# A change to a kernel

A Trainium2 kernel in raw Bass. Each change is traced through the code before it is run; then its result is given, and at the end why.

## The inputs

The reference program's inputs, by name, type and shape:

~~~text
L0_attn_x: float32 [16, 1024, 256]
L0_attn_Wq: float32 [128, 128]
L0_attn_Wk: float32 [128, 128]
L0_attn_Wv: float32 [128, 128]
L0_attn_Wo: float32 [256, 128]
L0_attn_bo: float32 [256]
L0_ffn_cn_w1: float32 [256, 256]
L0_ffn_cn_b1: float32 [256]
L0_ffn_cn_w2: float32 [256, 128]
L0_ffn_cn_b2: float32 [128]
L0_ffn_cn_w3: float32 [128, 64]
L0_ffn_cn_b3: float32 [64]
L0_ffn_cn_w4: float32 [64, 1]
L0_ffn_cn_b4: float32 [1]
L0_ffn_gc_w1: float32 [256, 128]
L0_ffn_gc_b1: float32 [128]
L0_ffn_gc_w2: float32 [128, 64]
L0_ffn_gc_b2: float32 [64]
L0_ffn_gc_w3: float32 [64, 1]
L0_ffn_gc_b3: float32 [1]
L0_ffn_adaptive_range: float32 [1]
~~~

## The kernel

This version passes the check below. Parts that the changes do not touch are left out, as marked.

~~~python
from contextlib import ExitStack
import concourse.bass as bass
from concourse import mybir
F32 = mybir.dt.float32
BF16 = mybir.dt.bfloat16
ACT = mybir.ActivationFunctionType
ALU = mybir.AluOpType
AX = mybir.AxisListType
P = 128
BANK = 512
EPS = 1e-5
TWO_ONES = 1.0 + 16256 * 2.0 ** -23
TERMS = [(0, 0), (0, 1), (0, 2), (1, 0), (1, 1), (2, 0)]
class Queue:
    def __init__(self):
        self.items, self.seen, self.last = [], {}, None
    def wait(self, *marks):
        for mark in marks:
            if mark is None:
                continue
            sem, value = mark
            if self.seen.get(id(sem), 0) < value:
                self.seen[id(sem)] = value
                self.items.append(lambda e, s=sem.sem, v=value: e.wait_ge(s, v))
    def do(self, emit, sem=None, by=1):
        if sem is None:
            self.items.append(emit)
            return None
        sem.value += by
        self.items.append(lambda e: emit(e).then_inc(sem.sem, by))
        self.last = (sem, sem.value)
        return self.last
# ... lines 33 to 35 left out
def attention_ffn_program(nc, a):
    N, S, E = a["x"].shape
    D = E // 2
    H = 16
    DH = D // H
    HP = H // 2
    NT = S // P
    NH = S // BANK
    TPH = BANK // P
    NG = H // 4
    ROWS = DH * len(TERMS)
    MROWS = 3
# ... lines 48 to 50 left out
    out_dram = a["out"].rearrange("n (p t) e -> n p t e", p=P)
    with ExitStack() as ctx:
        def sb(name, shape, dt=F32):
            return ctx.enter_context(nc.sbuf_tensor(name, shape, dt))
        def counter(name):
            return Counter(ctx.enter_context(nc.semaphore(name)))
        scoresT_ps = ctx.enter_context(nc.psum_tensor("scoresT_ps", [P, 4 * BANK], F32))
        max_ps = ctx.enter_context(nc.psum_tensor("max_ps", [P, 2 * BANK], F32))
        heads_ps = ctx.enter_context(nc.psum_tensor("heads_ps", [P, BANK], F32))
        misc_ps = ctx.enter_context(nc.psum_tensor("misc_ps", [P, BANK], F32))
        XS = 2
        x_in = sb("x_in", [P, NT, E])
        x_sb = sb("x_sb", [P, XS, NT, E])
        q_rows = sb("q_rows", [P, 2, HP, S], BF16)
        k_rows = sb("k_rows", [P, 2, HP, S], BF16)
        q_pad = sb("q_pad", [P, 2, 2, 2, BANK], BF16)
        q_pad_max = sb("q_pad_max", [P, 2, 2, BANK], BF16)
        v_sb = sb("v_sb", [P, 2, NT, H, DH + 2])
        NP = 2
        p_sb = sb("p_sb", [P, NP, 4, BANK])
        couple = sb("couple", [P, 4, BANK])
        headsT = sb("headsT", [P, NH, NG, BANK])
        parts = sb("parts", [P, 2, 3, S], BF16)
        tok = sb("tok", [P, NT, D])
        feat = sb("feat", [P, S])
        y_sb = sb("y_sb", [P, NT, E])
        y_flat = y_sb[:, :, :].rearrange("p t e -> p (t e)")
        proj_sb = [y_flat[:, 0:BANK], y_flat[:, BANK:2 * BANK]]
        rest_sb = [y_flat[:, 2 * BANK:3 * BANK], y_flat[:, 3 * BANK:4 * BANK]]
        state = sb("state", [P, 2, S])
        wq, wk, wv = sb("wq", [P, D]), sb("wk", [P, D]), sb("wv", [P, D])
        wo = sb("wo", [P, E])
        bo = sb("bo", [P, E])
        w1, w2, w3 = sb("w1", [P, 2, E]), sb("w2", [P, 2, D]), sb("w3", [P, D // 2])
        g1, g2 = sb("g1", [P, 2, D]), sb("g2", [P, D // 2])
        b1, b2, b3 = sb("b1", [P, 2]), sb("b2", [P, 1]), sb("b3", [D // 2, 1])
        gb1, gb2 = sb("gb1", [P, 1]), sb("gb2", [D // 2, 1])
        w4, g3 = sb("w4", [D // 2, 1]), sb("g3", [D // 2, 1])
        w4_all, g3_all = sb("w4_all", [D // 2, P]), sb("g3_all", [D // 2, P])
        b4, gb3, ar = sb("b4", [P, 1]), sb("gb3", [P, 1]), sb("ar", [P, 1])
        b4_half, gb3_half = sb("b4_half", [P, 1]), sb("gb3_half", [P, 1])
        ones = sb("ones", [D // 2, P])
        ident = sb("ident", [P, P])
        sign = sb("sign", [P, 1])
        tenth = sb("tenth", [P, 1])
        ar_token = sb("ar_token", [P, 1])
        ar_global = sb("ar_global", [P, 1])
        shift = sb("shift", [P, 1])
        MU = 2 * 2 * TPH
        max_parts = sb("max_parts", [P, 2, 2, MU])
        max_all = sb("max_all", [P, MU])
        max_rest = sb("max_rest", [P, MU])
        max_split = sb("max_split", [P, 2 * 2, MROWS, TPH], BF16)
        neg_rows = sb("neg_rows", [MROWS * MU, P], BF16)
        ident_bf = sb("ident_bf", [P, P], BF16)
        stats = sb("stats", [P, NT, 6])
        moments = sb("moments", [P, NT, 2])
        rstd = sb("rstd", [P, NT])
        offset = sb("offset", [P, NT])
        minus_half = sb("minus_half", [P, NT])
        recip = sb("recip", [P, H])
        sums = sb("sums", [P, 2, NH])
        mean_g = sb("mean_g", [P, 2])
        hg1, hg2, tg = sb("hg1", [P, 1]), sb("hg2", [D // 2, 1]), sb("tg", [P, 1])
        c_w = counter("weights_loaded")
# ... lines 116 to 122 stand in the diff
        c_st = counter("scoresT_done")
        c_pv = counter("pv_done")
        c_mm = counter("max_scores_done")
        c_mi = counter("misc_mm_done")
        c_ff = counter("ffn_mm_done")
        c_exp = counter("exp_done")
        c_act = counter("act_misc_done")
        c_red = counter("max_taken")
        c_dve = counter("dve_misc_done")
        c_pool = counter("pool_done")
        c_pad = counter("q_padded")
        pe, act, dve, pool, sp = Queue(), Queue(), Queue(), Queue(), Queue()
        def load(dst, src):
            return sp.do(lambda e: e.dma_start(dst, src), c_w, 16)
        def load_x_in(b, *free):
            sp.wait(*free)
            loaded_in[b] = sp.do(lambda e: e.dma_start(x_in[:, :, :], x_dram[b]), c_xin, 16)
        def load_x(b):
            slot = b % XS
            if b >= XS:
                sp.wait(stored[b - XS])
            loaded[b] = sp.do(lambda e: e.dma_start(x_sb[:, slot, :, :], x_dram[b]), c_x[slot], 16)
        loaded_in, loaded, stored = {}, {}, {}
# ... lines 146 to 155 left out
        load(g1[:, :, :], a["g1"].rearrange("(k p) n -> p k n", p=P))
        load(g2[:, :], a["g2"])
# ... lines 158 to 161 left out
        load(b3[:, :], a["b3"].rearrange("(p k) -> p k", k=1))
        load(gb1[:, :], a["gb1"].rearrange("(p k) -> p k", k=1))
        load(gb2[:, :], a["gb2"].rearrange("(p k) -> p k", k=1))
        load(b4[:, :], a["b4"].partition_broadcast(P))
        load(gb3[:, :], a["gb3"].partition_broadcast(P))
        weights = load(ar[:, :], a["ar"].partition_broadcast(P))
        m = pool.do(lambda e: e.memset(ident[:, :], 0.0), c_set_p)
        pool.wait(m)
        ident_set = pool.do(lambda e: e.affine_select(
            out=ident[:, :], in_=ident[:, :], compare_op=ALU.not_equal, fill=1.0, base=0,
            pattern=[[-1, P]], channel_multiplier=1), c_set_p)
        pool.wait(ident_set)
        pool.do(lambda e: e.tensor_copy(ident_bf[:, :], ident[:, :]), c_set_p)
        m = pool.do(lambda e: e.memset(minus_half[:, :], -0.5), c_set_p)
        m = pool.do(lambda e: e.memset(v_sb[:, :, :, :, DH:DH + 1], 1.0), c_set_p)
        ones_rows = lambda side: k_rows[64 * side + 32:64 * side + 64, :, :, :].rearrange(
            "p s h n -> p (s h n)").bitcast(F32)
        pool.wait(m)
        rows_set = pool.do(lambda e: e.memset(ones_rows(0), TWO_ONES), c_set_p)
# ... lines 181 to 196 stand in the diff
            dve.do(lambda e: e.tensor_scalar(gb3_half[:, :], gb3[:, :], 0.5, None, ALU.mult))
            dve.do(lambda e: e.tensor_scalar(tenth[:, :], sign[:, :], 0.1, None, ALU.mult))
            dve.do(lambda e: e.tensor_scalar(ar_token[:, :], sign[:, :], ar[:, 0:1], 0.3, ALU.mult, ALU.mult))
            derived = dve.do(lambda e: e.tensor_scalar(ar_global[:, :], sign[:, :], ar[:, 0:1], 0.7,
                                                       ALU.mult, ALU.mult), c_set)
            heads_free[0] = derived
# ... lines 203 to 210 stand in the diff
        v_ready, v_read = {}, {}
        main_end = {}
# ... lines 213 to 251 stand in the diff
            ready = yield from normalize(lambda t: tok[:, t, :], lambda t: x_in[:, t, 0:D], ready, st["tok"])
            if b + 1 < N:
# ... lines 254 to 278 stand in the diff
                    st["proj"][h] = m
                    yield from pause(3)
                    dve.wait(m)
                    m = dve.do(lambda e, mid=mid, rest=rest: e.tensor_copy(mid, rest), c_dve)
                    pool.wait(m)
                    st["rest"][h] = parts_ready = pool.do(
                        lambda e, mid=mid, lo=lo, rest=rest: e.tensor_tensor(lo, rest, mid, ALU.subtract), c_pool)
                    yield
            st["y"] = parts_ready
            return feat_ready, parts_ready
# ... lines 289 to 326 stand in the diff
                yield from pause(2)
# ... lines 328 to 362 stand in the diff
            ready = normalized[b]
# ... lines 364 to 407 stand in the diff
            for i, (h, g, side) in enumerate(sides):
                ready, u = ahead, (h * NG + g) % 2
                if i + 1 < len(sides):
                    ahead = pad(*sides[i + 1])
                if side == 0:
                    dve.wait(max_parts_read.get(u))
                n = 0
                for two in range(2):
                    for qb in range(TPH):
                        for kh in range(NH):
                            bank = max_ps[:, n % 2 * BANK:(n % 2 + 1) * BANK]
                            pe.wait(ready, reduced.get(n % 2))
                            pad_read[side] = m = pe.do(lambda e, bank=bank, s=side, t=two, q=qb, k=kh, p=2 * g + two:
                                                       e.matmul(bank, q_pad_max[:, s, t, q * P:(q + 1) * P],
                                                                k_rows[:, slot, p, k * BANK:(k + 1) * BANK],
                                                                start=True, stop=True), c_mm)
                            dve.wait(m)
                            col = (side * 2 + two) * TPH + qb
                            reduced[n % 2] = dve.do(lambda e, bank=bank, k=kh, c=col, u=u: e.tensor_reduce(
                                max_parts[:, u, k, c:c + 1], bank, AX.X, ALU.max), c_red)
                            n += 1
                            if side == 1 and n == 2 * TPH * NH:
                                stream["laying"] = lay_maxima(b, h, g, reduced[(n - 1) % 2])
                                next(stream["laying"])
                            yield
        stream = dict(batch=0, units=None, laying=None, count=0)
        def take_maxima(n):
            for _ in range(n):
# ... lines 436 to 438 left out
                if stream["units"] is None and b < N and b in rows_laid:
# ... lines 440 to 446 left out
        PER_GROUP = 2 * 2 * TPH * NH
        PER_BATCH = PER_GROUP * NH * NG
        SPLIT_TIME = 4
        reduced, pad_read, max_parts_read = {}, {}, {}
        def lay_maxima(b, h, g, ready):
            u = (h * NG + g) % 2
            dve.wait(ready, st["max_split"])
            max_parts_read[u] = m = dve.do(lambda e: e.tensor_tensor(
                max_all[:, :], max_parts[:, u, 0, :], max_parts[:, u, 1, :], ALU.max), c_dve)
            by_head = lambda tile: tile[:, :].rearrange("p (s q) -> p s q", q=TPH)
            hi, mid, lo = (max_split[:, :, j, :] for j in range(MROWS))
            pool.wait(m, st["max_split_read"])
            m = pool.do(lambda e: e.tensor_copy(hi, by_head(max_all)), c_pool)
            pool.wait(m)
            m = pool.do(lambda e: e.tensor_tensor(by_head(max_rest), by_head(max_all), hi, ALU.subtract), c_pool)
            pool.wait(m)
            m = pool.do(lambda e: e.tensor_copy(mid, by_head(max_rest)), c_pool)
            pool.wait(m)
            st["max_split"] = m = pool.do(lambda e: e.tensor_tensor(lo, by_head(max_rest), mid, ALU.subtract), c_pool)
# ... lines 466 to 476 stand in the diff
                for two in range(2):
                    at, n = 64 * side + ROWS, MROWS * TPH * (2 * side + two)
                    m = sp.do(lambda e, at=at, n=n, p=2 * g + two: e.dma_start(
                        q_rows[at:at + MROWS, b % 2, p, h * BANK:(h + 1) * BANK],
                        neg_rows[n:n + MROWS * TPH, :]), c_mrows, 16)
            st["neg_rows_read"] = mrows_laid[b, h, g] = m
        step_no = [0]
        LAY_TIME = 16
        PAD_AT = 4
        def needed(b, group):
            return min(b * PER_BATCH + (group + 1) * PER_GROUP + LAY_TIME, N * PER_BATCH)
        def pace(b, pieces):
            group, piece = divmod(pieces - 1 + 3 * (NT - PAD_AT), 3 * NT)
            return max(1, -(-(needed(b, group + 1) - stream["count"]) // (3 * NT - piece)))
        def pad_unit(b, h, g):
            u = (h * NG + g) % 2
            while stream["count"] < needed(b, h * NG + g) and stream["batch"] in rows_laid:
# ... lines 494 to 500 stand in the diff
                    q_pad[r, u, s, :, :], q_rows[r, b % 2, 2 * g:2 * g + 2, h * BANK:(h + 1) * BANK]), c_pad)
        padded = {}
        def attention_steps(b):
            slot = b % 2
            todo = [(h, g, kb) for h in range(NH) for g in range(NG) for kb in range(NT)]
            last = None
            def scores(n, h, g, kb, two):
                pair = 2 * g + two
                pe.wait(padded[b, h, g], exp_mark.get((n - 1, two)), ffn_banks[0])
                for side in range(2):
                    bank = scoresT_ps[:, (2 * two + side) * BANK:(2 * two + side + 1) * BANK]
                    f = lambda e, s=side, bank=bank: e.matmul(
                        bank, k_rows[:, slot, pair, kb * P:(kb + 1) * P], q_pad[:, (h * NG + g) % 2, s, two, :],
                        start=True, stop=True)
                    m = pe.do(f, c_st if side else None)
                unit_read[0, (h * NG + g) % 2] = m
                act.wait(m, pv_mark.get(n - NP), ffn_temps[0])
                exp_mark[n, two] = act.do(lambda e: e.activation(
                    p_sb[:, n % NP, 2 * two:2 * two + 2, :].rearrange("p h n -> p (h n)"),
                    scoresT_ps[:, 2 * two * BANK:(2 * two + 2) * BANK], ACT.Exp, scale=SCALE), c_exp)
            def weigh(n, h, g, kb):
                pe.wait(exp_mark[n, 0], exp_mark[n, 1], v_ready[b])
                if kb == 0:
                    pe.wait(heads_free[0])
                for j in range(4):
                    f = lambda e, j=j: e.matmul(
                        heads_ps[32 * j:32 * j + DH + 1, :], v_sb[:, slot, kb, 4 * g + j, 0:DH + 1],
                        p_sb[:, n % NP, j, :], start=(kb == 0), stop=(kb == NT - 1))
                    m = pe.do(f, c_pv if j == 3 else None)
                pv_mark[n] = m
                if kb == NT - 1:
                    act.wait(m, headsT_read.get((b - 1, h)))
                    heads_free[0] = heads_evac[b, h] = act.do(lambda e: e.activation(
                        headsT[:, h, g, :], heads_ps[:, :], ACT.Copy), c_act)
            units = [(b, h, g) for h in range(NH) for g in range(NG)] + [(b + 1, 0, 0)]
            if (b, 0, 0) not in padded:
                pad_unit(b, 0, 0)
            for h, g, kb in todo:
                if kb == PAD_AT:
                    nxt = units[h * NG + g + 1]
                    if nxt[0] in rows_laid:
# ... lines 542 to 550 left out
                last = (n, h, g, kb)
# ... lines 552 to 554 left out
        unit_read = {}
        heads_free, ffn_banks, ffn_temps = [None], [None], [None]
        def coupling(b):
# ... lines 558 to 562 left out
            bank = lambda c, i: scoresT_ps[:, (2 * c + i) * BANK:(2 * c + i + 1) * BANK]
# ... lines 564 to 569 left out
            cols = [slice(c * BANK, (c + 1) * BANK) for c in range(NH)]
            ready = {c: [state_ready[b]] for c in range(NH)}
# ... lines 572 to 575 left out
            def first(c, m):
                pe.wait(*ready[c])
# ... lines 578 to 582 left out
            def second(c):
# ... lines 584 to 589 left out
            def third(c):
                pe.wait(hidden[c])
                mk = matmul(bank(c, 1)[0:D // 2, :], w3[:, :], h2(c), 0, 1)
                hidden[c] = gelu(h3(c), bank(c, 1)[0:D // 2, :], b3[:, 0:1], mk)
                return
                yield
            def fourth(c):
                pe.wait(hidden[c])
                mk = matmul(bank(c, 0), w4_all[:, :], h3(c), 0, 1)
                act.wait(mk, *(last_tf.get(c) or ()))
                wrote = act.do(lambda e: e.activation(tf(c), bank(c, 0), ACT.Tanh, bias=b4_half[:, 0:1],
                                                      scale=0.5), c_act)
# ... lines 602 to 604 left out
                cs = act.do(lambda e: e.activation(tf(c), tf(c), ACT.Identity, bias=shift[:, 0:1],
                                                   scale=ar_token[:, 0:1]), c_act)
# ... lines 607 to 609 left out
            def twist(c):
                pool.wait(scaled[c], tw[0])
                t1 = pool.do(lambda e: e.tensor_tensor(twist_a, tf(c), state[:, 1, cols[c]], ALU.mult), c_pool)
                dve.wait(scaled[c], tw[1])
                t2 = dve.do(lambda e: e.tensor_tensor(twist_b, tf(c), state[:, 0, cols[c]], ALU.mult), c_dve)
                last_tf[c] = [t1, t2]
            def update(c):
                A, B = state[:, 0, cols[c]], state[:, 1, cols[c]]
                pool.wait(*last_tf[c])
                u1 = pool.do(lambda e: e.tensor_tensor(A, A, twist_a, ALU.add), c_pool)
                dve.wait(*last_tf[c])
                u2 = dve.do(lambda e: e.tensor_tensor(B, B, twist_b, ALU.subtract), c_dve)
                tw[:] = [u1, u2]
                ready[c] = [u1, u2]
            def matmul(out, lhs, rhs, k, of):
                return pe.do(lambda e: e.matmul(out, lhs, rhs, start=(k == 0), stop=(k == of - 1)),
                             c_ff if k == of - 1 else None)
            def gelu(dst, src, bias, mk):
                act.wait(mk)
                return act.do(lambda e: e.activation(dst, src, ACT.Gelu, bias=bias), c_act)
            for cycle in range(3):
                for layer, room, half, step in (
                        (first(0, 0), 1, 1, update), (first(0, 1), 1, 0, None), (first(1, 0), 1, 0, None),
                        (second(0), 1, 0, None), (first(1, 1), 2, 0, None), (third(0), 1, 0, None),
                        (second(1), 1, 0, None), (fourth(0), 2, 0, None), (third(1), 2, 0, twist),
                        (fourth(1), 2, 0, update), (nothing(), 2, 1, twist)):
                    for _ in layer:
                        yield 1
                    yield room
                    if step and half in scaled:
# ... lines 640 to 646 stand in the diff
            m = dve.do(lambda e: e.tensor_tensor(mean_g[:, :], sums[:, :, 0], sums[:, :, 1], ALU.add), c_dve)
            dve.wait(m)
            g_read[b] = m
# ... lines 650 to 670 stand in the diff
                                                               ALU.mult, ALU.add), c_pool)
            yield
        def valid(b):
            return 0 <= b < N
        def take(gen, n):
            for _ in range(n):
                if next(gen, "end") == "end":
                    return False
            return True
        def nothing():
            return
            yield
        for b in range(-2, N + 2):
            kept = {}
            if valid(b - 1) and (b - 1) not in loaded:
                load_x(b - 1)
            def background(b=b, kept=kept):
                if valid(b - 2) and b < N:
                    yield from pause(3)
                    yield from finish(b - 2, y_sb, [st["y"]])
                if valid(b - 1) and b < N:
                    yield from divide_heads(b - 1, 1)
                    yield from project_out(b - 1)
                    yield from pause(3)
                    yield from transpose_state(b - 1)
                if valid(b + 2):
                    kept["qk"] = yield from project_qk(b + 2)
            back = background()
            if valid(b):
                pieces, first_half = 0, 3 * (NG * NT + 2)
                for _ in attention_steps(b):
                    pieces += 1
                    take_maxima(pace(b, pieces))
                    if not take(back, 1) and pieces > first_half and (b, 0) not in divided:
                        back = divide_heads(b, 0)
                        take(back, 1)
                take(back, 1000)
# ... lines 708 to 715 stand in the diff
            if valid(b + 2):
                lay_rows(b + 2, kept["qk"][1], main_end.get(b))
                values = project_v(b + 2, kept["qk"][0], main_end.get(b))
# ... lines 719 to 735 stand in the diff
                    take(late, 2)
                    if n % 4 == 3:
                        take(values, 1)
            take(values, 1000)
            take(late, 1000)
        for b in range(max(0, N - XS), N):
            sp.wait(stored[b])
        block = ctx.enter_context(nc.Block())
        for register, queue in ((block.sync, sp), (block.tensor, pe), (block.scalar, act), (block.vector, dve),
                                (block.gpsimd, pool)):
            @register
            def _(e, queue=queue):
                for f in queue.items:
                    f(e)
def kernel(**inputs):
    import numpy as np
    import concourse.bacc as bacc
    from concourse.bass_utils import run_bass_kernel_spmd
    arr = {k: np.asarray(v) for k, v in inputs.items()}
    by_side = lambda w: np.ascontiguousarray(w.reshape(8, 2, 8, 128).transpose(3, 1, 2, 0).reshape(128, 128))
    given = {
# ... lines 757 to 762 left out
        "g1": arr["L0_ffn_gc_w1"], "gb1": arr["L0_ffn_gc_b1"], "g2": arr["L0_ffn_gc_w2"], "gb2": arr["L0_ffn_gc_b2"],
# ... lines 764 to 775 left out
~~~

## The check

Each version is built for the chip and then run in the instruction-level simulator with its race detector on. The run must end, and the outputs must be finite and agree with the reference within bounds. A version can fail by a data race, a semaphore race, a deadlock, NaN or inf, wrong values, a read of memory that it has not written, or a refusal by the build. The simulator fills memory that was never written with NaN and refuses most reads of bytes that still belong to an earlier tile. The race detector takes semaphore waits and drains, with what follows from them, as order. Queue order serves between TensorE's matmuls and transposes, except in the row-tile case below; on another engine it does not order a compute instruction's write after an earlier compute instruction's read, whatever the distance. It also counts as data races, when nothing orders them, two engines on one PSUM bank and 32-partition quadrant, reads included; two matmuls from different row tiles of one tiling mode into one bank and quadrant; and two Pool instructions in which different Q7 cores both read or both write the same 16 partitions, the cores being counted from each operand's start partition. A wait on an engine's compute instruction covers its earlier compute instructions. Most reads of SBUF or PSUM bytes last written under another tensor's name are refused, padding included.

## Change 1, to the kernel above

~~~diff
--- before.py
+++ after.py
@@ -116,7 +116,7 @@
         c_xin = counter("x_in_loaded")
         c_x = [counter(f"x_loaded{i}") for i in range(XS)]
         c_out = [counter(f"out_stored{i}") for i in range(XS)]
-        c_rows = [counter(f"rows_laid{i}") for i in range(2)]
+        c_rows = [[counter(f"rows_laid{i}_side{s}") for s in range(2)] for i in range(2)]
         c_mrows = counter("max_rows_laid")
         c_set = counter("constants_set")
         c_set_p = counter("constants_pool")
@@ -181,16 +181,16 @@
         pool.wait(rows_set)
         sp.wait(rows_set)
         pe.wait(ident_set, weights)
+        dve.do(lambda e: e.memset(sign[0:D // 2, :], 1.0))
+        dve.do(lambda e: e.memset(sign[D // 2:D, :], -1.0))
+        dve.do(lambda e: e.memset(q_pad[:, :, :, :, :], 0.0))
+        dve.do(lambda e: e.memset(q_pad_max[:, :, :, :], 0.0))
+        dve.do(lambda e: e.memset(heads_ps[:, :], 0.0))
+        ones_set = dve.do(lambda e: e.memset(ones[:, :], 1.0), c_set)
+        def set_rows():
+            sp.wait(dve.do(lambda e: e.memset(ones_rows(1), TWO_ONES), c_set))
         def derive_constants():
-            set_rows = dve.do(lambda e: e.memset(ones_rows(1), TWO_ONES), c_set)
-            sp.wait(set_rows)
-            dve.do(lambda e: e.memset(heads_ps[:, :], 0.0))
-            dve.do(lambda e: e.memset(sign[0:D // 2, :], 1.0))
-            dve.do(lambda e: e.memset(sign[D // 2:D, :], -1.0))
-            dve.do(lambda e: e.memset(q_pad[:, :, :, :, :], 0.0))
-            dve.do(lambda e: e.memset(q_pad_max[:, :, :, :], 0.0))
-            m = dve.do(lambda e: e.memset(ones[:, :], 1.0), c_set)
-            dve.wait(m, weights)
+            dve.wait(ones_set, weights)
             dve.do(lambda e: e.tensor_scalar(w4_all[:, :], ones[:, :], w4[:, 0:1], None, ALU.mult))
             dve.do(lambda e: e.tensor_scalar(g3_all[:, :], ones[:, :], g3[:, 0:1], None, ALU.mult))
             dve.do(lambda e: e.tensor_scalar(b4_half[:, :], b4[:, :], 0.5, None, ALU.mult))
@@ -203,8 +203,9 @@
             pe.wait(derived, rows_set)
             act.wait(derived)
             pool.wait(derived)
-        st = dict(misc=None, tok=None, feat=None, y=None, state=None, parts=[None, None], proj=[None, None], rest=[None, None],
-                  mom=(), recip=None, max_split=None, max_split_read=None, neg_rows_read=None)
+        st = dict(tok=None, feat=None, y=None, state=None, proj=[None, None], rest=[None, None],
+                  mom=[(), ()], recip=None, max_split=None, max_split_read=None, neg_rows_read=None)
+        st.update({bank: None for bank in range(4)})
         exp_mark, st_mark, pv_mark, heads_evac = {}, {}, {}, {}
         headsT_read = {}
         rows_laid, mrows_laid = {}, {}
@@ -213,39 +214,53 @@
         def pause(n):
             for _ in range(n):
                 yield
+        banks = [misc_ps[:, :], max_ps[:, 0:BANK], max_ps[:, BANK:2 * BANK], heads_ps[:, :]]
+        MISC, MAX, HEADS = 0, (1, 2), 3
+        rotation = [MISC, *MAX]
         def misc_job(emits):
-            pe.wait(st["misc"])
+            rotation.append(rotation.pop(0))
+            bank = rotation[-1]
+            pe.wait(st[bank])
             for f in emits[:-1]:
-                pe.do(f)
-            return pe.do(emits[-1], c_mi)
-        def row_stats(src, ready, buf_free=None):
-            dve.wait(ready, *st["mom"])
-            for t in range(NT):
+                pe.do(lambda e, f=f: f(e, banks[bank]))
+            return bank, pe.do(lambda e: emits[-1](e, banks[bank]), c_mi)
+        def row_stats(src, ready, blocks=range(NT)):
+            of = slice(blocks[0], blocks[-1] + 1)
+            dve.wait(ready)
+            for half in {t // TPH for t in blocks}:
+                dve.wait(*st["mom"][half])
+            for t in blocks:
                 m = dve.do(lambda e, t=t: e.bn_stats(stats[:, t, :], src(t)), c_dve)
                 yield
             dve.wait(m)
-            for t in range(NT):
+            for t in blocks:
                 m = dve.do(lambda e, t=t: e.bn_aggr(moments[:, t, :], stats[:, t, :]), c_dve)
             pool.wait(m)
-            m = pool.do(lambda e: e.tensor_scalar(rstd[:, :], moments[:, :, 1], EPS, None, ALU.add), c_pool)
+            m = pool.do(lambda e: e.tensor_scalar(rstd[:, of], moments[:, of, 1], EPS, None, ALU.add), c_pool)
             pool.wait(m)
-            m = pool.do(lambda e: e.tensor_tensor(rstd[:, :], rstd[:, :], minus_half[:, :], ALU.pow), c_pool)
-            m = pool.do(lambda e: e.tensor_scalar(offset[:, :], moments[:, :, 0], -1.0, None, ALU.mult), c_pool)
+            m = pool.do(lambda e: e.tensor_tensor(rstd[:, of], rstd[:, of], minus_half[:, of], ALU.pow), c_pool)
+            m = pool.do(lambda e: e.tensor_scalar(offset[:, of], moments[:, of, 0], -1.0, None, ALU.mult), c_pool)
             pool.wait(m)
-            return pool.do(lambda e: e.tensor_tensor(offset[:, :], offset[:, :], rstd[:, :], ALU.mult), c_pool)
-        def normalize(dst, src, ready, *free):
-            pool.wait(ready, *free)
+            return pool.do(lambda e: e.tensor_tensor(offset[:, of], offset[:, of], rstd[:, of], ALU.mult), c_pool)
+        def normalize(dst, src, ready, *free, blocks=range(NT), late=False):
+            helper, c_helper, every = (dve, c_dve, 2) if late else (pool, c_pool, 4)
+            helper.wait(ready, *free)
             act.wait(ready, *free)
-            for t in range(NT):
-                if t % 4 == 0:
-                    mp = pool.do(lambda e, t=t: e.tensor_scalar(dst(t), src(t), moments[:, t, 0:1], rstd[:, t:t + 1],
-                                                                ALU.subtract, ALU.mult), c_pool)
+            for t in blocks:
+                if t % every == 0:
+                    mp = helper.do(lambda e, t=t: e.tensor_scalar(dst(t), src(t), moments[:, t, 0:1], rstd[:, t:t + 1],
+                                                                  ALU.subtract, ALU.mult), c_helper)
                 else:
                     ma = act.do(lambda e, t=t: e.activation(dst(t), src(t), ACT.Identity, bias=offset[:, t:t + 1],
                                                             scale=rstd[:, t:t + 1]), c_act)
                     yield
-            st["mom"] = [mp, ma]
+            for half in {t // TPH for t in blocks}:
+                st["mom"][half] = [mp, ma]
             return [mp, ma]
+        def add_to(xb, y, ready, late):
+            adder, c_adder = (dve, c_dve) if late else (pool, c_pool)
+            adder.wait(*ready)
+            return adder.do(lambda e: e.tensor_tensor(xb, xb, y, ALU.add), c_adder)
         def project_qk(b):
             ready = yield from row_stats(lambda t: x_in[:, t, :], loaded_in[b])
             yield from pause(3)
@@ -254,25 +269,25 @@
                 load_x_in(b + 1, *ready)
             for h in range(NH):
                 pe.wait(*ready)
-                m = misc_job([lambda e, t=t: e.transpose(misc_ps[:, t % TPH * P:(t % TPH + 1) * P], tok[:, t, :],
+                bank, m = misc_job([lambda e, ps, t=t: e.transpose(ps[:, t % TPH * P:(t % TPH + 1) * P], tok[:, t, :],
                                                          ident[:, :]) for t in range(h * TPH, (h + 1) * TPH)])
                 st["tok"] = m
                 act.wait(m, st["feat"])
-                st["misc"] = feat_ready = act.do(lambda e, h=h: e.activation(
-                    feat[:, h * BANK:(h + 1) * BANK], misc_ps[:, :], ACT.Copy), c_act)
+                st[bank] = feat_ready = act.do(lambda e, ps=banks[bank], h=h: e.activation(
+                    feat[:, h * BANK:(h + 1) * BANK], ps[:, :], ACT.Copy), c_act)
                 yield from pause(2)
             for i, w in enumerate((wq, wk)):
                 for h in range(NH):
                     cols = slice(h * BANK, (h + 1) * BANK)
                     pe.wait(feat_ready)
-                    m = misc_job([lambda e, w=w, c=cols: e.matmul(misc_ps[:, :], w[:, :], feat[:, c],
+                    bank, m = misc_job([lambda e, ps, w=w, c=cols: e.matmul(ps[:, :], w[:, :], feat[:, c],
                                                                   start=True, stop=True)])
                     st["feat"] = m
                     hi, mid, lo = (parts[:, i, j, cols] for j in range(3))
                     proj, rest = proj_sb[h], rest_sb[h]
-                    act.wait(m, st["proj"][h], st["y"], st["parts"][i])
-                    got = act.do(lambda e, proj=proj: e.activation(proj, misc_ps[:, :], ACT.Copy), c_act)
-                    st["misc"] = got = act.do(lambda e, hi=hi: e.activation(hi, misc_ps[:, :], ACT.Copy), c_act)
+                    act.wait(m, st["proj"][h], st["y"], *rows_laid.get(b - 1, ()))
+                    got = act.do(lambda e, ps=banks[bank], proj=proj: e.activation(proj, ps[:, :], ACT.Copy), c_act)
+                    st[bank] = got = act.do(lambda e, ps=banks[bank], hi=hi: e.activation(hi, ps[:, :], ACT.Copy), c_act)
                     pool.wait(got, st["rest"][h])
                     m = pool.do(lambda e, hi=hi, proj=proj, rest=rest: e.tensor_tensor(rest, proj, hi, ALU.subtract),
                                 c_pool)
@@ -289,38 +304,39 @@
         def lay_rows(b, parts_ready, *free):
             slot = b % 2
             sp.wait(parts_ready, *free)
-            for i, rows in enumerate((q_rows, k_rows)):
-                for side in range(2):
+            for last, todo in enumerate((((1, 0), (1, 1), (0, 0)), ((0, 1),))):
+                for i, side in todo:
+                    rows = (q_rows, k_rows)[i]
                     for n, term in enumerate(TERMS):
                         at = 64 * side + DH * n
                         m = sp.do(lambda e, i=i, s=side, at=at, part=term[i], rows=rows: e.dma_start(
-                            rows[at:at + DH, slot, :, :], parts[64 * s:64 * s + 64, i, part, :]), c_rows[slot], 16)
-            rows_laid[b] = m
-            st["parts"] = [m, m]
+                            rows[at:at + DH, slot, :, :], parts[64 * s:64 * s + 64, i, part, :]), c_rows[slot][last],
+                            16)
+                rows_laid.setdefault(b, []).append(m)
         def project_v(b, feat_ready, *free):
             for h in range(NH):
                 pe.wait(feat_ready)
-                m = misc_job([lambda e, t=t: e.matmul(misc_ps[:, t % TPH * P:(t % TPH + 1) * P],
+                bank, m = misc_job([lambda e, ps, t=t: e.matmul(ps[:, t % TPH * P:(t % TPH + 1) * P],
                                                       feat[:, t * P:(t + 1) * P], wv[:, :], start=True, stop=True)
                               for t in range(h * TPH, (h + 1) * TPH)])
                 st["feat"] = m
                 act.wait(m, *free)
-                v_ready[b] = st["misc"] = act.do(lambda e, h=h: e.activation(
+                v_ready[b] = st[bank] = act.do(lambda e, ps=banks[bank], h=h: e.activation(
                     v_sb[:, b % 2, h * TPH:(h + 1) * TPH, :, 0:DH],
-                    misc_ps[:, :].rearrange("p (t h d) -> p t h d", t=TPH, h=H), ACT.Copy), c_act)
+                    ps[:, :].rearrange("p (t h d) -> p t h d", t=TPH, h=H), ACT.Copy), c_act)
                 yield
         def divide_heads(b, h):
             for t in range(h * TPH, (h + 1) * TPH):
                 cols = slice(t % TPH * P, (t % TPH + 1) * P)
                 pe.wait(heads_evac[b, h])
-                m = misc_job([lambda e, g=g, c=cols: e.transpose(misc_ps[:, g * P:(g + 1) * P], headsT[:, h, g, c],
+                bank, m = misc_job([lambda e, ps, g=g, c=cols: e.transpose(ps[:, g * P:(g + 1) * P], headsT[:, h, g, c],
                                                                  ident[:, :]) for g in range(NG)])
                 headsT_read[b, h] = m
-                by_head = misc_ps[:, :].rearrange("p (h c) -> p h c", h=H)
+                by_head = banks[bank][:, :].rearrange("p (h c) -> p h c", h=H)
                 dve.wait(m, st["recip"])
                 m = dve.do(lambda e, v=by_head: e.reciprocal(recip[:, :], v[:, :, DH]), c_dve)
                 dve.wait(m, st["tok"])
-                st["misc"] = st["recip"] = done = dve.do(lambda e, t=t, v=by_head: e.tensor_tensor(
+                st[bank] = st["recip"] = done = dve.do(lambda e, t=t, v=by_head: e.tensor_tensor(
                     tok[:, t, :].rearrange("p (h d) -> p h d", h=H), v[:, :, 0:DH],
                     recip[:, :].unsqueeze(2).to_broadcast([P, H, DH]), ALU.mult), c_dve)
                 divided[b, h] = done
@@ -328,35 +344,36 @@
         divided = {}
         def project_out(b):
             xb = x_sb[:, b % XS, :, :]
+            late = b == N - 1
             for h in range(NH):
                 pe.wait(divided[b, h])
-                m = misc_job([lambda e, t=t: e.transpose(misc_ps[:, t % TPH * P:(t % TPH + 1) * P], tok[:, t, :],
+                bank, m = misc_job([lambda e, ps, t=t: e.transpose(ps[:, t % TPH * P:(t % TPH + 1) * P], tok[:, t, :],
                                                          ident[:, :]) for t in range(h * TPH, (h + 1) * TPH)])
                 st["tok"] = m
                 act.wait(m, st["feat"])
-                st["misc"] = feat_ready = act.do(lambda e, h=h: e.activation(
-                    feat[:, h * BANK:(h + 1) * BANK], misc_ps[:, :], ACT.Copy), c_act)
+                st[bank] = feat_ready = act.do(lambda e, ps=banks[bank], h=h: e.activation(
+                    feat[:, h * BANK:(h + 1) * BANK], ps[:, :], ACT.Copy), c_act)
                 yield from pause(2)
             for t in range(0, NT, 2):
                 pe.wait(feat_ready)
-                m = misc_job([lambda e, t=t, u=u: e.matmul(misc_ps[:, u * E:(u + 1) * E],
+                bank, m = misc_job([lambda e, ps, t=t, u=u: e.matmul(ps[:, u * E:(u + 1) * E],
                                                            feat[:, (t + u) * P:(t + u + 1) * P], wo[:, :],
                                                            start=True, stop=True) for u in range(2)])
                 st["feat"] = m
                 dve.wait(m, st["y"])
-                st["misc"] = y_ready = dve.do(lambda e, t=t: e.tensor_tensor(
-                    y_sb[:, t:t + 2, :], misc_ps[:, :].rearrange("p (u e) -> p u e", u=2),
+                st[bank] = y_ready = dve.do(lambda e, ps=banks[bank], t=t: e.tensor_tensor(
+                    y_sb[:, t:t + 2, :], ps[:, :].rearrange("p (u e) -> p u e", u=2),
                     bo[:, :].unsqueeze(1).to_broadcast([P, 2, E]), ALU.add), c_dve)
                 yield from pause(2)
             ready = yield from row_stats(lambda t: y_sb[:, t, :], y_ready)
             yield from pause(3)
-            ready = yield from normalize(lambda t: y_sb[:, t, :], lambda t: y_sb[:, t, :], ready)
-            pool.wait(*ready, loaded[b])
-            ready = pool.do(lambda e: e.tensor_tensor(xb, xb, y_sb[:, :, :], ALU.add), c_pool)
+            ready = yield from normalize(lambda t: y_sb[:, t, :], lambda t: y_sb[:, t, :], ready,
+                                         late=late)
+            ready = add_to(xb, y_sb[:, :, :], [*ready, loaded[b]], late)
             yield from pause(8)
             ready = yield from row_stats(lambda t: xb[:, t, :], ready)
             yield from pause(3)
-            ready = yield from normalize(lambda t: y_sb[:, t, :], lambda t: xb[:, t, :], ready)
+            ready = yield from normalize(lambda t: y_sb[:, t, :], lambda t: xb[:, t, :], ready, late=late)
             normalized[b] = ready
         normalized = {}
         def transpose_state(b):
@@ -364,44 +381,46 @@
             for half in range(2):
                 for h in range(NH):
                     pe.wait(*ready)
-                    m = misc_job([lambda e, t=t, f=half: e.transpose(
-                        misc_ps[:, t % TPH * P:(t % TPH + 1) * P], y_sb[:, t, f * P:(f + 1) * P], ident[:, :])
+                    bank, m = misc_job([lambda e, ps, t=t, f=half: e.transpose(
+                        ps[:, t % TPH * P:(t % TPH + 1) * P], y_sb[:, t, f * P:(f + 1) * P], ident[:, :])
                         for t in range(h * TPH, (h + 1) * TPH)])
                     st["y"] = m
                     act.wait(m, st["state"], g_read.get(b - 1))
-                    st["misc"] = state_ready[b] = act.do(lambda e, f=half, h=h: e.activation(
-                        state[:, f, h * BANK:(h + 1) * BANK], misc_ps[:, :], ACT.Copy,
+                    st[bank] = state_ready[b] = act.do(lambda e, ps=banks[bank], f=half, h=h: e.activation(
+                        state[:, f, h * BANK:(h + 1) * BANK], ps[:, :], ACT.Copy,
                         accum_out=sums[:, f, h:h + 1]), c_act)
                     yield from pause(2)
         state_ready, g_read, updated = {}, {}, {}
-        def finish(b, y_sb, last_use):
-            slot = b % XS
-            xb = x_sb[:, slot, :, :]
-            for t in range(0, NT, 2):
-                pe.wait(*updated[b])
-                m = misc_job([lambda e, t=t, u=u, f=f: e.transpose(
-                    misc_ps[:, u * E + f * P:u * E + (f + 1) * P], state[:, f, (t + u) * P:(t + u + 1) * P], ident[:, :])
+        def finish(b, y_sb, last_use, blocks=range(NT)):
+            slot, late = b % XS, b >= N - 2
+            of = slice(blocks[0], blocks[-1] + 1)
+            for t in blocks[::2]:
+                pe.wait(*updated[b, t // TPH])
+                bank, m = misc_job([lambda e, ps, t=t, u=u, f=f: e.transpose(
+                    ps[:, u * E + f * P:u * E + (f + 1) * P], state[:, f, (t + u) * P:(t + u + 1) * P], ident[:, :])
                     for u in range(2) for f in range(2)])
                 st["state"] = m
                 act.wait(m, *last_use)
-                st["misc"] = y_ready = act.do(lambda e, t=t: e.activation(
-                    y_sb[:, t:t + 2, :], misc_ps[:, :].rearrange("p (u e) -> p u e", u=2), ACT.Copy), c_act)
+                st[bank] = y_ready = act.do(lambda e, ps=banks[bank], t=t: e.activation(
+                    y_sb[:, t:t + 2, :], ps[:, :].rearrange("p (u e) -> p u e", u=2), ACT.Copy), c_act)
                 yield from pause(2)
-            ready = yield from row_stats(lambda t: y_sb[:, t, :], y_ready)
+            ready = yield from row_stats(lambda t: y_sb[:, t, :], y_ready, blocks)
             yield from pause(3)
-            ready = yield from normalize(lambda t: y_sb[:, t, :], lambda t: y_sb[:, t, :], ready)
-            pool.wait(*ready)
-            st["y"] = ready = pool.do(lambda e: e.tensor_tensor(xb, xb, y_sb[:, :, :], ALU.add), c_pool)
+            ready = yield from normalize(lambda t: y_sb[:, t, :], lambda t: y_sb[:, t, :], ready, blocks=blocks,
+                                         late=late)
+            st["y"] = ready = add_to(x_sb[:, slot, of, :], y_sb[:, of, :], ready, late)
             sp.wait(ready)
-            stored[b] = sp.do(lambda e: e.dma_start(out_dram[b], xb), c_out[slot], 16)
+            stored[b] = sp.do(lambda e: e.dma_start(out_dram[b][:, of, :], x_sb[:, slot, of, :]), c_out[slot], 16)
             yield
         def maxima(b):
             slot = b % 2
-            dve.wait(rows_laid[b])
+            if b == 0:
+                rotation[:] = [MISC]
+                reduced.update({n: st[bank] for n, bank in enumerate(MAX)})
             sides = [(h, g, side) for h in range(NH) for g in range(NG) for side in range(2)]
             def pad(h, g, side):
                 rows = slice(64 * side, 64 * side + ROWS)
-                dve.wait(pad_read.get(side))
+                dve.wait(rows_laid[b][side], pad_read.get(side))
                 return dve.do(lambda e: e.tensor_copy(
                     q_pad_max[rows, side, :, :], q_rows[rows, slot, 2 * g:2 * g + 2, h * BANK:(h + 1) * BANK]), c_pad)
             ahead = pad(*sides[0])
@@ -466,11 +485,12 @@
             for _ in range(SPLIT_TIME):
                 yield
             pe.wait(m)
-            st["max_split_read"] = m = misc_job([lambda e: e.matmul(
-                misc_ps[0:MU * MROWS, 0:P], max_split[:, :, :, :].rearrange("p s j q -> p (s j q)"), ident_bf[:, :],
+            bank, m = misc_job([lambda e, ps: e.matmul(
+                ps[0:MU * MROWS, 0:P], max_split[:, :, :, :].rearrange("p s j q -> p (s j q)"), ident_bf[:, :],
                 start=True, stop=True)])
+            st["max_split_read"] = m
             act.wait(m, st["neg_rows_read"])
-            st["misc"] = m = act.do(lambda e: e.activation(neg_rows[:, :], misc_ps[0:MU * MROWS, 0:P], ACT.Copy,
+            st[bank] = m = act.do(lambda e, ps=banks[bank]: e.activation(neg_rows[:, :], ps[0:MU * MROWS, 0:P], ACT.Copy,
                                                            scale=-1.0), c_act)
             sp.wait(m, main_end.get(b - 2))
             for side in range(2):
@@ -494,7 +514,7 @@
                 take_maxima(1)
             while (b, h, g) not in mrows_laid:
                 take_maxima(1)
-            dve.wait(rows_laid[b], mrows_laid[b, h, g], unit_read.get((0, u)))
+            dve.wait(*rows_laid[b], mrows_laid[b, h, g], unit_read.get((0, u)))
             for side in range(2):
                 rows = slice(64 * side, 64 * side + ROWS + MROWS)
                 padded[b, h, g] = dve.do(lambda e, r=rows, s=side: e.tensor_copy(
@@ -640,7 +660,8 @@
                         step(half)
                     next(gl, None)
             update(1)
-            updated[b] = [*ready[0], *ready[1]]
+            for c in range(NH):
+                updated[b, c] = ready[c]
         last_tf, shift_ready = {}, {}
         def global_net(b):
             dve.wait(state_ready[b])
@@ -650,21 +671,21 @@
             m = dve.do(lambda e: e.tensor_scalar(mean_g[:, :], mean_g[:, :], 1.0 / S, None, ALU.mult), c_dve)
             yield
             pe.wait(m)
-            m = misc_job([lambda e, k=k: e.matmul(misc_ps[:, 0:1], g1[:, k, :], mean_g[:, k:k + 1], start=(k == 0),
+            bank, m = misc_job([lambda e, ps, k=k: e.matmul(ps[:, 0:1], g1[:, k, :], mean_g[:, k:k + 1], start=(k == 0),
                                                   stop=(k == 1)) for k in range(2)])
             act.wait(m)
-            st["misc"] = m = act.do(lambda e: e.activation(hg1[:, :], misc_ps[:, 0:1], ACT.Gelu, bias=gb1[:, 0:1]), c_act)
+            st[bank] = m = act.do(lambda e, ps=banks[bank]: e.activation(hg1[:, :], ps[:, 0:1], ACT.Gelu, bias=gb1[:, 0:1]), c_act)
             yield
             pe.wait(m)
-            m = misc_job([lambda e: e.matmul(misc_ps[0:D // 2, 0:1], g2[:, :], hg1[:, :], start=True, stop=True)])
+            bank, m = misc_job([lambda e, ps: e.matmul(ps[0:D // 2, 0:1], g2[:, :], hg1[:, :], start=True, stop=True)])
             act.wait(m)
-            st["misc"] = m = act.do(lambda e: e.activation(hg2[:, :], misc_ps[0:D // 2, 0:1], ACT.Gelu,
+            st[bank] = m = act.do(lambda e, ps=banks[bank]: e.activation(hg2[:, :], ps[0:D // 2, 0:1], ACT.Gelu,
                                                            bias=gb2[:, 0:1]), c_act)
             yield
             pe.wait(m)
-            m = misc_job([lambda e: e.matmul(misc_ps[:, 0:1], g3_all[:, :], hg2[:, :], start=True, stop=True)])
+            bank, m = misc_job([lambda e, ps: e.matmul(ps[:, 0:1], g3_all[:, :], hg2[:, :], start=True, stop=True)])
             act.wait(m)
-            st["misc"] = m = act.do(lambda e: e.activation(tg[:, :], misc_ps[:, 0:1], ACT.Tanh, bias=gb3_half[:, 0:1],
+            st[bank] = m = act.do(lambda e, ps=banks[bank]: e.activation(tg[:, :], ps[:, 0:1], ACT.Tanh, bias=gb3_half[:, 0:1],
                                                            scale=0.5), c_act)
             pool.wait(m)
             shift_ready[b] = pool.do(lambda e: e.tensor_scalar(shift[:, :], tg[:, :], ar_global[:, 0:1], tenth[:, 0:1],
@@ -708,8 +729,12 @@
                 if (b, 0) not in divided:
                     take(divide_heads(b, 0), 1000)
             elif b < 0:
-                while take(back, 1):
+                for n in range(1000):
+                    if not take(back, 1):
+                        break
                     take_maxima(1)
+                    if b == -2 and n == NT:
+                        set_rows()
                 if b == -2:
                     derive_constants()
             values = nothing()
@@ -719,17 +744,22 @@
             late = nothing()
             if b == N - 1:
                 load_x(N - 1)
+                st.update({MAX[0]: reduced[0], MAX[1]: reduced[1], HEADS: heads_free[0]})
+                rotation[:] = [MISC, *MAX, HEADS]
                 def late_out():
                     yield from divide_heads(N - 1, 1)
                     yield from project_out(N - 1)
                 late = late_out()
             elif b == N:
                 for last in range(max(0, N - 2), N - 1):
-                    late = finish(last, x_in, st["mom"])
+                    late = finish(last, x_in, [*st["mom"][0], *st["mom"][1]])
                     take(late, 2 * NT // 2)
                 take(transpose_state(N - 1), 1000)
             elif b == N + 1:
-                take(finish(N - 1, x_in, [st["y"]]), 1000)
+                first, second = (finish(N - 1, x_in, [st["y"]], range(h * TPH, (h + 1) * TPH)) for h in range(NH))
+                take(first, TPH)
+                while take(second, 1) | take(first, 1):
+                    pass
             if valid(b - 1):
                 for n, room in enumerate(coupling(b - 1)):
                     take_maxima(room)
~~~

### Trace

1. Hunks, in order.
- `c_rows` becomes two counters per slot.
- The DVE memsets move ahead of `derive_constants`. `set_rows()` holds the `ones_rows(1)` memset and its `sp.wait`.
- `st` loses `misc` and `parts`; `mom` is kept per half; one mark per PSUM bank appears.
- `misc_job` rotates over `misc_ps`, the two `max_ps` banks and later `heads_ps`, and returns `(bank, m)`.
- `row_stats`, `normalize` and `finish` take `blocks`; `late` moves Pool work to DVE; `add_to` is new.
- `lay_rows` reorders its DMAs and stores two marks. `pad`, `pad_unit` and the `parts` writer wait on those.
- `maxima(0)` takes the `max_ps` banks back; iteration N-1 releases them with `heads_ps`.
- `updated` is keyed by half, the last `finish` runs as two interleaved halves, and the b<0 loop calls `set_rows` at n == NT.

2. Sizes. `y_flat` holds four 512-column pieces beside [NT, E], and `w.reshape(8, 2, 8, 128)` gives D=128, E=256. So NT=8, NH=2, TPH=4, DH=8, ROWS=48, MU=16. No SBUF tensor grows. PSUM stays at 4+2+1+1 = 8 banks.

3. Constants. `c_set` counts ones_set=1, set_rows=2, derived=3, all on DVE. Does `set_rows` always run before rows are laid? At b=-2 the background is `project_qk(0)`, whose `row_stats` alone yields 8 times, so n reaches 8. `lay_rows(0)` is emitted after the loop, so its DMAs into partitions 96..111 follow `sp.wait` on the memset of 96..127. PE gets `derived`, later on DVE, which covers the memset. `dve.wait(ones_set, weights)` covers `sign`, the pads' zeros and the `heads_ps` memset before anything rewrites them. This start-up order holds.

4. Row DMAs. Group 0 is k side 0, k side 1, q side 0: 3 × 6 × 16 = 288 on `c_rows[slot][0]`. Group 1 is q side 1: 96 on `c_rows[slot][1]`. Could side 0's matmul see unlaid k rows? It reads all 128 partitions of `k_rows`, and `pad` waits `rows_laid[b][0]`, the full 288, including both k sides. `q_pad_max[:, 0]` has zeros outside rows 0..47. Side 1's pad waits `rows_laid[b][1]`. Each wait is for a full total, as the Trainium skill's "DMA: Bandwidth & Descriptors" requires, since partial counts tell nothing.

5. Could batch b+2's increments meet batch b's wait? `lay_rows(b+2)` has `main_end.get(b)` and its own `parts_ready` before it; DVE passed b's waits while padding b. ACT's wait `*rows_laid.get(b - 1, ())` sits in `project_qk(b)`, ahead of the `project_qk(b+1)` evacuations that `lay_rows(b+1)` waits for. The list has both entries when read, because `lay_rows` is no generator. Thus neither counter can be met by the wrong batch. The definition of `main_end` is left out.

6. Rotation, first trips. `rotation=[0,1,2]`: job 0 pops 0 and uses bank 0, job 1 bank 1, job 2 bank 2, job 3 bank 0 after `pe.wait(st[0])`. Does any generator yield between `misc_job` and `st[bank] = ...`? In every site the reader is emitted without a yield; `divide_heads` emits reciprocal and multiply together, and `project_qk` marks the second of its two ACT reads. `banks[bank]` is bound as a default or inside one `misc_job` call, so late binding does no harm.

7. Handover to maxima. `lay_rows(0)` and all of `project_v(0)` are emitted at b=-2. The first `take_maxima` after that starts `maxima(0)`, which sets `rotation[:] = [MISC]` and `reduced` = marks of banks 1 and 2. Its first two matmuls use `pe.wait(ready, reduced.get(n % 2))`, so they follow the ACT reads; DVE's reduce waits for the matmul. The bank-collision rule of "PSUM — Partial Sum Buffer" covers reads by two engines too, and here they are ordered.

8. Release at N-1. `pad_unit` consumes up to N*PER_BATCH units and waits until every unit is in `mrows_laid`. The last trip has n=14 and n=15, so `reduced[0]` and `reduced[1]` are the last reads of both banks. `heads_free[0]` is the final evacuation, and attention ends there. Accumulation bits: transposes and `start=True` groups begin cleanly; `global_net` keeps its two matmuls adjacent. `g3_all` has K=64, yet its bank is retaken only after an engine read its predecessor's result.

9. What did the single `st["misc"]` order besides the bank? `tok`: writers wait `st["tok"]`. `feat`: ACT waits `st["feat"]`. `recip`: `st["recip"]`. `state`: `st["state"]` and `g_read`. `y_sb`: `st["y"]`. `hg1` and `hg2` are written by ACT after a PE mark, and the skill's "TensorE: Matmul & The Clock Gate" says matmuls complete in program order, so the older reads are over. `mean_g` follows `state_ready[b]`, reached through a PE transpose later than the previous batch's read. Nothing leaned on the lost wait alone.

10. Late statistics. With every=2 and blocks 4..7, DVE takes t=4,6 and ACT 5,7, so `mp` and `ma` both exist. `helper.wait(ready)` is a Pool mark following `bn_aggr`. Next, `bn_stats` waits `st["mom"][half]`, then Pool waits that DVE mark before overwriting `rstd` or `offset`. `add_to` waits both normalizers. Operands are fp32 SBUF from partition 0, with fp32 `[P,1]` scalars.

11. x_in reuse at iteration N. `last_use` is now DVE plus ACT marks; are the old Pool reads of `x_in` covered? The DVE normalizer waited for Pool's `offset`, issued later than those reads, so yes. ACT's own reads fall under the ACT mark. `take(late, 8)` emits all four transpose jobs (two yields each) before `transpose_state(N-1)`, whose ACT write waits `st["state"]`.

12. Last finish. Both generators capture `st["y"]`, the DVE add of `finish(N-2)`, which waited for ACT's normalization, so ACT may overwrite `x_in`. Half h waits `updated[N-1, h]`, and tokens t*128 with t//4=h lie in that state chunk. Stats slices and output slices are disjoint. Two stores add 32 to `c_out[slot]`; `stored[N-1]` is the final total. `|` steps both generators until both end. The name `first` does not disturb `coupling`, which has its own.

13. Deadlock: every new mark is already emitted when a queue waits on it, so no cycle over queues can form.

14. Weighing: no fault was found. The riskiest new access is PE writing `max_ps` and `heads_ps` as miscellaneous banks, closed by `pe.wait(st[bank])` with `reduced.update(...)` and `st.update({MAX[0]: ...})`. The remaining risk is in the omitted lines and a missed cross-engine hazard. The forecast is that the version passes.

Verdict before the run: it passes the check (chance of passing: 85 in 100).

### Result

The version passed the check.

## Why change 1 passed

A near version read memory that it had not written, or went out of bounds:

~~~text
RuntimeError: Attempt to read data for sbuf tensor k_rows (id: 9) accessed memory that's partially uninitialized
~~~

From that version to this one:

~~~diff
--- before.py
+++ after.py
@@ -305,10 +305,12 @@
             slot = b % 2
             sp.wait(parts_ready, *free)
-            for side in range(2):
-                for i, rows in enumerate((q_rows, k_rows)):
+            for last, todo in enumerate((((1, 0), (1, 1), (0, 0)), ((0, 1),))):
+                for i, side in todo:
+                    rows = (q_rows, k_rows)[i]
                     for n, term in enumerate(TERMS):
                         at = 64 * side + DH * n
                         m = sp.do(lambda e, i=i, s=side, at=at, part=term[i], rows=rows: e.dma_start(
-                            rows[at:at + DH, slot, :, :], parts[64 * s:64 * s + 64, i, part, :]), c_rows[slot][side], 16)
+                            rows[at:at + DH, slot, :, :], parts[64 * s:64 * s + 64, i, part, :]), c_rows[slot][last],
+                            16)
                 rows_laid.setdefault(b, []).append(m)
         def project_v(b, feat_ready, *free):
~~~

The most fragile place is the split of one row counter per slot into two. `maxima` now lets `pad(h, g, 0)` go once `rows_laid[b][0]` is met, and the matmul waits on that pad through `ready`. Yet the matmul's moving operand `k_rows[:, slot, p, k * BANK:(k + 1) * BANK]` spans all 128 partitions. The zeros that `q_pad_max` holds outside its side's rows do not stop the read.

The line that keeps this right is `(((1, 0), (1, 1), (0, 0)), ((0, 1),))`. The first mark stands for k side 0, k side 1 and q side 0: 18 DMAs, 288 on `c_rows[slot][0]`. Only q side 1, 96 on the other counter, comes later. Within `maxima` only side 1's pad reads it, and `pad_unit`, which also reads it, waits on both marks.

The near version looped by side, so its first mark covered q and k of side 0 alone, 192. The k DMAs of side 1 were the last to be issued and were covered by the second mark. The simulator refused a read of `k_rows` as "partially uninitialized", likely this matmul reaching partitions 64 to 95, since `ones_rows(1)` fills only 96 to 127. Rule, from the code and the message: waits or drains, with what follows from them, must cover every partition the instruction reads. Before the change, one mark stood for all 24 DMAs.

The trace in hindsight. The forecast was right. Step 4 decided it: it asked whether side 0's matmul could see unlaid k rows, noted the 128-partition read, and closed it with the full 288, "including both k sides". The recounts hold: 3 × 6 × 16 = 288 and 6 × 16 = 96, `set_rows` reached at n = 8, last trips n = 14 and 15, eight yields for four jobs. One reason in step 3 is a yield short: the eight yields of `row_stats` bring the loop only to n = 7, and the ninth, from the `pause(3)` that follows in `project_qk`, brings it to n = 8. The conclusion stands. Step 13 claimed freedom from deadlock in one sentence without walking the queues; the pass settles that for the simulator. Step 5 leaned partly on `main_end`, whose definition is left out. The pass also settles the bank handovers of steps 7 and 8 under the race detector; a chip run is not run.

To carry over. When one completion mark over several DMAs is split so that a consumer can start sooner, list every partition the consumer's operands read, including rows multiplied by zeros, and check that the earlier mark covers the DMAs that write them.
